# Reordering of the first phase's start-up work and of the scan-token reloads across the sync, tensor, scalar and vector queues

A Trainium2 kernel in raw Bass, reviewed for correctness before it was run.

## The reference

~~~python
import numpy as np
import jax
import jax.numpy as jnp
def _softmax(x, axis=-1):
    return jax.nn.softmax(x, axis=axis)
def _gelu(x):
    return jax.nn.gelu(x, approximate=True)
def _silu(x):
    return jax.nn.silu(x)
def _sigmoid(x):
    return jax.nn.sigmoid(x)
def _layernorm(x, axis=-1, eps=1e-05):
    m = jnp.mean(x, axis=axis, keepdims=True)
    v = jnp.var(x, axis=axis, keepdims=True)
    return (x - m) / jnp.sqrt(v + eps)
def _scatter_add(tgt, idx, src, axis=0):
    return tgt.at[idx].add(src)
def _segment_sum(src, seg, n):
    return jax.ops.segment_sum(src, seg, n)
kernel_name = 'mk_perceiver_d1_seqx_r4_2cc050'
def setup_inputs(seed: int=0):
    np.random.seed(seed)
    _w = jnp.asarray
    def _rec_inputs():
        import jax
        import jax.numpy as jnp
        _rk = jax.random.key(seed)
        x = 7.22e-05 + 1 * jax.random.normal(jax.random.fold_in(_rk, 1), (128, 32, 256), jnp.float32)
        _lenS = 32 - jax.random.randint(jax.random.fold_in(_rk, 7), (128,), 0, max(1, 32 // 4) + 1, jnp.int32)
        _lenS2 = 257 - jax.random.randint(jax.random.fold_in(_rk, 8), (128,), 0, max(1, 257 // 4) + 1, jnp.int32)
        _ctx_1024P = jax.random.normal(jax.random.fold_in(_rk, 11), (128, 16, 256), jnp.float32)
        _ctx_1024c = jax.random.dirichlet(jax.random.fold_in(_rk, 511), 0.3 * jnp.ones((16,), jnp.float32), (128, 257))
        _ctx_1024t = jnp.einsum('bsk,bkd->bsd', _ctx_1024c, _ctx_1024P)
        _ctx_1024t = _ctx_1024t * jax.lax.rsqrt(jnp.mean(jnp.square(_ctx_1024t)) + 1e-12) * 0.953939
        ctx_1024 = -0.000514642 + 1.00011 * (_ctx_1024t + 0.3 * jax.random.normal(jax.random.fold_in(_rk, 611), (128, 257, 256), jnp.float32))
        return (x, ctx_1024)
    x, ctx_1024 = _rec_inputs()
    def _L0_xattn_setup():
        import jax, jax.numpy as jnp
        import numpy as np
        B, L_ENC, L_DEC, D = (16, 128, 128, 256)
        key = jax.random.key(seed)
        k1, k2, k3, k4, k5, k6 = jax.random.split(key, 6)
        encoder_hc = jax.random.normal(k1, (B, L_ENC, D), dtype=jnp.float32)
        decoder_hq = jax.random.normal(k2, (B, L_DEC, D), dtype=jnp.float32)
        w_sim = jax.random.normal(k3, (3 * D,), dtype=jnp.float32) * 0.02
        b_sim = jax.random.normal(k4, (1,), dtype=jnp.float32) * 0.02
        W_qv = jax.random.normal(k5, (4 * D, D), dtype=jnp.float32) * 0.02
        b_qv = jax.random.normal(k6, (D,), dtype=jnp.float32) * 0.02
        return {'encoder_hc': encoder_hc, 'decoder_hq': decoder_hq, 'w_sim': w_sim, 'b_sim': b_sim, 'W_qv': W_qv, 'b_qv': b_qv}
    _L0_xattn_all = _L0_xattn_setup()
    _L0_xattn_in = {k: v for k, v in _L0_xattn_all.items() if k in ('w_sim', 'b_sim', 'W_qv', 'b_qv')}
    del _L0_xattn_all
    def _L0_attn_setup():
        import jax, jax.numpy as jnp
        import numpy as np
        LN_EPS = 1e-05
        key = jax.random.key(seed)
        ks = jax.random.split(key, 7)
        B, L, D, N = (8, 512, 256, 16)
        x = jax.random.normal(ks[0], (B, L, D), jnp.float32)
        A = jax.random.normal(ks[1], (D, N, N), jnp.float32) * (0.2 / np.sqrt(N))
        Bp = jax.random.normal(ks[2], (D, N), jnp.float32)
        Cp = jax.random.normal(ks[3], (D, N), jnp.float32)
        Dp = jax.random.normal(ks[4], (D,), jnp.float32)
        Wg = jax.random.normal(ks[5], (D, D), jnp.float32) / np.sqrt(D)
        bg = jnp.zeros((D,), jnp.float32)
        gamma = jnp.ones((D,), jnp.float32)
        beta = jnp.zeros((D,), jnp.float32)
        return dict(x=x, A=A, Bp=Bp, Cp=Cp, Dp=Dp, Wg=Wg, bg=bg, gamma=gamma, beta=beta)
    _L0_attn_all = _L0_attn_setup()
    _L0_attn_in = {k: v for k, v in _L0_attn_all.items() if k in ('A', 'Bp', 'Cp', 'Dp', 'Wg', 'bg', 'gamma', 'beta')}
    del _L0_attn_all
    def _L0_ffn_setup():
        import jax, jax.numpy as jnp
        import numpy as np
        def _bitlinear(x, w_latent):
            scale = jax.lax.stop_gradient(jnp.clip(jnp.mean(jnp.abs(w_latent), axis=1, keepdims=True), 1e-05, None))
            tern = jnp.clip(jnp.round(w_latent / scale), -1.0, 1.0)
            w = w_latent + jax.lax.stop_gradient(tern - w_latent)
            return x @ (w * scale).T
        key = jax.random.key(seed)
        ks = jax.random.split(key, 6)
        dim, hidden, rank = (256, 1024, 16)
        B, S = (4, 1024)
        x = jax.random.normal(ks[0], (B, S, dim), dtype=jnp.float32)
        w_fc = 0.02 * jax.random.normal(ks[1], (hidden, dim), dtype=jnp.float32)
        w_proj = 0.02 * jax.random.normal(ks[2], (dim, hidden), dtype=jnp.float32)
        u = 0.02 * jax.random.normal(ks[3], (hidden, rank), dtype=jnp.float32)
        v = 0.02 * jax.random.normal(ks[4], (rank, dim), dtype=jnp.float32)
        fast_b = jax.random.normal(ks[5], (rank, rank), dtype=jnp.float32)
        gate = jnp.float32(0.05)
        return {'x': x, 'fast_b': fast_b, 'w_fc': w_fc, 'w_proj': w_proj, 'u': u, 'v': v, 'gate': gate}
    _L0_ffn_all = _L0_ffn_setup()
    _L0_ffn_in = {k: v for k, v in _L0_ffn_all.items() if k in ('fast_b', 'w_fc', 'w_proj', 'u', 'v', 'gate')}
    del _L0_ffn_all
    return {'x': x, 'ctx_1024': ctx_1024, 'L0_xattn_w_sim': _L0_xattn_in['w_sim'], 'L0_xattn_b_sim': _L0_xattn_in['b_sim'], 'L0_xattn_W_qv': _L0_xattn_in['W_qv'], 'L0_xattn_b_qv': _L0_xattn_in['b_qv'], 'L0_attn_A': _L0_attn_in['A'], 'L0_attn_Bp': _L0_attn_in['Bp'], 'L0_attn_Cp': _L0_attn_in['Cp'], 'L0_attn_Dp': _L0_attn_in['Dp'], 'L0_attn_Wg': _L0_attn_in['Wg'], 'L0_attn_bg': _L0_attn_in['bg'], 'L0_attn_gamma': _L0_attn_in['gamma'], 'L0_attn_beta': _L0_attn_in['beta'], 'L0_ffn_fast_b': _L0_ffn_in['fast_b'], 'L0_ffn_w_fc': _L0_ffn_in['w_fc'], 'L0_ffn_w_proj': _L0_ffn_in['w_proj'], 'L0_ffn_u': _L0_ffn_in['u'], 'L0_ffn_v': _L0_ffn_in['v'], 'L0_ffn_gate': _L0_ffn_in['gate']}
def reference(x, ctx_1024, L0_xattn_w_sim, L0_xattn_b_sim, L0_xattn_W_qv, L0_xattn_b_qv, L0_attn_A, L0_attn_Bp, L0_attn_Cp, L0_attn_Dp, L0_attn_Wg, L0_attn_bg, L0_attn_gamma, L0_attn_beta, L0_ffn_fast_b, L0_ffn_w_fc, L0_ffn_w_proj, L0_ffn_u, L0_ffn_v, L0_ffn_gate):
    import jax
    import jax.numpy as jnp
    def _L0_xattn_ref(encoder_hc, decoder_hq, w_sim, b_sim, W_qv, b_qv):
        import jax, jax.numpy as jnp
        import numpy as np
        B, L_ENC, L_DEC, D = (16, 128, 128, 256)
        d = encoder_hc.shape[-1]
        w1, w2, w3 = (w_sim[:d], w_sim[d:2 * d], w_sim[2 * d:])
        Sim = (encoder_hc @ w1)[:, :, None] + (decoder_hq @ w2)[:, None, :] + jnp.einsum('bid,bjd->bij', encoder_hc * w3, decoder_hq) + b_sim[0]
        A = jax.nn.softmax(Sim, axis=2)
        hq_hat = jnp.einsum('bij,bjd->bid', A, decoder_hq)
        Batt = jax.nn.softmax(jnp.max(Sim, axis=2), axis=1)
        hc_bar = jnp.einsum('bi,bid->bd', Batt, encoder_hc)[:, None, :]
        hc_hat = jnp.broadcast_to(hc_bar, encoder_hc.shape)
        feats = jnp.concatenate([encoder_hc, hq_hat, encoder_hc * hq_hat, encoder_hc * hc_hat], axis=-1)
        hcq = feats @ W_qv + b_qv
        return hcq
    def _L0_attn_ref(x, A, Bp, Cp, Dp, Wg, bg, gamma, beta):
        import jax, jax.numpy as jnp
        import numpy as np
        LN_EPS = 1e-05
        gate = jax.nn.sigmoid(jnp.einsum('bld,ed->ble', x, Wg) + bg)
        xg = x * gate
        Bsz, L, D = xg.shape
        N = A.shape[-1]
        def step(s, xt):
            s = jnp.einsum('bdn,dnm->bdm', s, A) + xt[..., None] * Bp
            y = jnp.einsum('bdn,dn->bd', s, Cp) + Dp * xt
            return (s, y)
        s0 = jnp.zeros((Bsz, D, N), xg.dtype)
        _, ys = jax.lax.scan(step, s0, jnp.moveaxis(xg, 1, 0))
        y = jnp.moveaxis(ys, 0, 1) + xg
        mu = jnp.mean(y, axis=-1, keepdims=True)
        var = jnp.var(y, axis=-1, keepdims=True)
        return (y - mu) * jax.lax.rsqrt(var + LN_EPS) * gamma + beta
    def _L0_ffn_ref(x, fast_b, w_fc, w_proj, u, v, gate):
        import jax, jax.numpy as jnp
        import numpy as np
        def _bitlinear(x, w_latent):
            scale = jax.lax.stop_gradient(jnp.clip(jnp.mean(jnp.abs(w_latent), axis=1, keepdims=True), 1e-05, None))
            tern = jnp.clip(jnp.round(w_latent / scale), -1.0, 1.0)
            w = w_latent + jax.lax.stop_gradient(tern - w_latent)
            return x @ (w * scale).T
        h = _bitlinear(x, w_fc) + gate * (x @ v.T @ fast_b.T @ u.T)
        r = jnp.maximum(h, 0.0)
        return _bitlinear(r * r, w_proj)
    x = x + _L0_xattn_ref(_layernorm(x, axis=-1), ctx_1024, L0_xattn_w_sim, L0_xattn_b_sim, L0_xattn_W_qv, L0_xattn_b_qv)
    x = x + _L0_attn_ref(_layernorm(x, axis=-1), L0_attn_A, L0_attn_Bp, L0_attn_Cp, L0_attn_Dp, L0_attn_Wg, L0_attn_bg, L0_attn_gamma, L0_attn_beta)
    x = x + _L0_ffn_ref(_layernorm(x, axis=-1), L0_ffn_fast_b, L0_ffn_w_fc, L0_ffn_w_proj, L0_ffn_u, L0_ffn_v, L0_ffn_gate)
    return x
_drawn_inputs = setup_inputs
def setup_inputs(seed=0):
    import zlib
    import numpy as np
    out = dict(_drawn_inputs(seed))
    spreads = {'L0_attn_bg': (0.0, 0.337), 'L0_attn_gamma': (1.0, 0.2), 'L0_attn_beta': (0.0, 0.1)}
    factors = {'L0_xattn_b_qv': 2.827,
     'L0_ffn_fast_b': 8.0,
     'L0_ffn_w_fc': 2.922,
     'L0_ffn_u': 8.0,
     'L0_ffn_v': 8.0}
    for name, (base, spread) in spreads.items():
        noise = np.random.default_rng([zlib.crc32(name.encode()), seed]).standard_normal(out[name].shape)
        drawn = base * np.exp(spread * noise) if base else spread * noise
        out[name] = jnp.asarray(drawn.astype(out[name].dtype))
    for name, factor in factors.items():
        out[name] = (out[name] * factor).astype(out[name].dtype)
    return out
~~~

## The kernel before

This version passed the check below.

Parts that the change does not touch are left out, as marked.

~~~python
from contextlib import ExitStack
import numpy as np
import concourse.bass as bass
from concourse import mybir
F32 = mybir.dt.float32
F32R = mybir.dt.float32r
ALU = mybir.AluOpType
ACT = mybir.ActivationFunctionType
AX = mybir.AxisListType
P = 128
EPS = 1e-5
def at_least(eng, sem, count):
    if isinstance(count, int) and count <= 0:
        return
    eng.wait_ge(sem, count)
def known(eng, count):
    return count if isinstance(count, int) else eng.snap(eng.to_reg(count))
def own_waits(eng, ident_made):
    eng.wait_ge(ident_made, 2)
def perceiver_layer(nc, x, ctx, w_sim, b_sim, W_qv, b_qv, A, Bp, Cp, Dp, Wg, bg, gamma, beta,
                    fast_b, w_fc, w_proj, u, v, gate, out):
    BATCH, L, D = x.shape
    J = ctx.shape[1]
    JT = (J - 1) // P
    KD = D // P
    NB = P // L
    GROUPS = BATCH // NB
    N = A.shape[1]
    HID = w_fc.shape[0]
    MT = HID // P
    RANK = u.shape[1]
    CQ = D // NB
    CH = 4
    TOK = CH * P
    CHUNKS = GROUPS // CH
    LAG = L - 1
# ... lines 37 to 39 left out
    gated_dram = nc.dram_tensor("gated_tokens", [BATCH * L, D], F32, kind="Internal").ap()
    scan_dram = nc.dram_tensor("scan_tokens", [BATCH * L, D], F32, kind="Internal").ap()
    SHIFTS = 8
    impulse_dram = nc.dram_tensor("impulse", [D, SHIFTS, 2 * L], F32, kind="Internal").ap()
# ... lines 44 to 47 left out
    with ExitStack() as whole:
        def sb(name, shape, dt=F32, scope=whole):
            return scope.enter_context(nc.sbuf_tensor(name, shape, dt))
        def ps(name, scope, shape=(P, 512)):
            return scope.enter_context(nc.psum_tensor(name, list(shape), F32))
        def sem(name):
            return whole.enter_context(nc.semaphore(name))
# ... lines 55 to 109 left out
        with ExitStack() as one:
# ... lines 111 to 113 left out
            SQUARES = KD * N * N
# ... lines 115 to 183 left out
            end_loaded = [sem(f"end_loaded{p}") for p in range(2)]
            gated_stored = [sem(f"gated_stored{p}") for p in range(2)]
            masks_made = sem("masks_made")
            zeroed = sem("zeroed")
            wg_turned = sem("wg_turned")
            wgT_ready = sem("wgT_ready")
            ends_turned = sem("ends_turned")
            endsT_ready = sem("endsT_ready")
            bn1_done, mv1_done, ve1_done, rstd1_done = (sem(n) for n in ("bn1_done", "mv1_done", "ve1_done", "rstd1_done"))
            bn2_done, mv2_done, ve2_done, rstd2_done = (sem(n) for n in ("bn2_done", "mv2_done", "ve2_done", "rstd2_done"))
# ... lines 194 to 239 left out
            CONSTS = 4
            LATE = 7
            STATE_LOADS = 4
            STEPS = 2
            STATE_START = 2
            STATE_END = STATE_START + L // STEPS
            FIRST = 4
# ... lines 247 to 258 left out
            def stages(base, k):
                g = base + k
                if isinstance(g, int):
                    return g, g % 2, g < GROUPS, 1 <= g <= GROUPS, g >= 2
                return g, k, True, True, True
            def min_groups(g):
                return min(g, GROUPS) if isinstance(g, int) else g
            def sixteen(base, k, back):
                if isinstance(base, int):
                    return 16 * ((base + k - back) // 2 + 1)
                return base * 8 + 16 * ((k - back) // 2 + 1)
            block = one.enter_context(nc.Block())
            @block.sync
            def _(sp):
# ... lines 273 to 284 left out
                load_ctx(0, 0)
                sp.dma_start(ends[:, :], ctx[:, J - 1, :]).then_inc(consts_loaded, 16)
                sp.dma_start(w23[:, :, :], bass.AP(tensor=w_sim.tensor, offset=D, ap=[[1, P], [D, 2], [P, KD]]),
                             allow_slow_non_contiguous=True).then_inc(consts_loaded, 16)
                sp.dma_start(w1_all[:, :], everywhere(w_sim[0:D])).then_inc(consts_loaded, 16)
                sp.dma_start(bsim_all[:, :], everywhere(b_sim)).then_inc(consts_loaded, 16)
                load_end(0, 0)
                load_x(1, 1)
                load_ctx(1, 1)
                load_end(1, 1)
                sp.dma_start(wqv[:, :, :], W_qv.rearrange("(k p) n -> p k n", p=P)).then_inc(late_loaded, 16)
                sp.dma_start(wg_in[:, :, :], Wg.rearrange("(k p) n -> p k n", p=P)).then_inc(late_loaded, 16)
                sp.dma_start(bqv_all[:, :], everywhere(b_qv)).then_inc(late_loaded, 16)
                sp.dma_start(bg_all[:, :], everywhere(bg)).then_inc(late_loaded, 16)
                sp.dma_start(beta_all[:, :], everywhere(beta)).then_inc(late_loaded, 16)
                sp.dma_start(gamma_all[:, :], everywhere(gamma)).then_inc(late_loaded, 16)
                sp.dma_start(d_sb[:, :], Dp.rearrange("(k p) -> p k", p=P),
                             allow_slow_non_contiguous=True).then_inc(late_loaded, 16)
                sp.dma_start(a_sb[:, :, :], A.rearrange("(k p) n m -> p k (n m)", p=P)).then_inc(states_in, 16)
                sp.dma_start(v_new[:, :, :], Bp.rearrange("(k p) n -> p k n", p=P)).then_inc(states_in, 16)
                sp.dma_start(states[:, :, 0, :], Bp.rearrange("(k p) n -> p k n", p=P)).then_inc(states_in, 16)
                sp.dma_start(c_sb[:, :, :], Cp.rearrange("(k p) n -> p k n", p=P)).then_inc(states_in, 16)
                def scan_load(first_group, groups):
                    for q in range(NB):
                        rows = gated_dram[bass.ds(first_group * P, groups * P), :]
# ... lines 310 to 313 left out
                def step(base, k, _):
                    g, p, has_a, has_b, has_c = stages(base, k)
                    inside = not isinstance(g, int)
                    if inside or g + 2 < GROUPS:
                        at_least(sp, hc_ready, g + 1)
                        load_x(g + 2, p)
                        at_least(sp, attended, g + 1)
                        load_ctx(g + 2, p)
                        at_least(sp, hq_ready, g + 1)
                        load_end(g + 2, p)
                    if has_c:
                        at_least(sp, gated_ready, g - 1)
                        sp.dma_start(gated_dram[bass.ds((g - 2) * P, P), :], gated[p][:, :]
                                     ).then_inc(gated_stored[p], 16)
                for i in range(2):
                    step(i, 0, ())
                def body(base):
                    step(base, 0, ())
                    step(base, 1, ())
                    sp.wait_ge(gated_stored[0], base * 8)
                    sp.wait_ge(gated_stored[1], base * 8)
                    scan_load(base - 2, 2)
                body(2)
                with sp.Fori(FIRST // 2, STATE_END // 2) as pair:
                    body(pair * 2)
                sp.wait_ge(impulse_ready, 1)
                for c in range(KD):
                    sp.dma_start(impulse_dram[c * P:(c + 1) * P, :, :],
                                 impulse[:, c, :].unsqueeze(1).broadcast_to([P, SHIFTS, 2 * L])).then_inc(impulse_stored, 16)
                with sp.Fori(STATE_END // 2, GROUPS // 2 - 1) as pair:
                    body(pair * 2)
                sp.wait_ge(impulse_stored, 16 * KD)
                sp.wait_ge(zeroed, FIRST)
                def toeplitz_load(q):
                    for first in range(0, L, SHIFTS):
                        src = bass.AP(tensor=impulse_dram.tensor, offset=q * CQ * SHIFTS * 2 * L + LAG - first,
                                      ap=[[2 * L - 1, SHIFTS], [SHIFTS * 2 * L, CQ], [1, L]])
                        sp.dma_start(toeplitz[q * L + first:q * L + first + SHIFTS, :, q * L:(q + 1) * L], src
                                     ).then_inc(toeplitz_loaded, 16)
                sp.dma_start(fc_in[:, :, :], w_fc.rearrange("(m p) d -> p m d", p=P)).then_inc(fc_loaded, 16)
                toeplitz_load(0)
                for i in range(GROUPS - 2, GROUPS, 2):
                    step(i, 0, ())
                    sp.dma_start(proj_in[:, :, :], w_proj.rearrange("(k p) h -> p k h", p=P)).then_inc(proj_loaded, 16)
                    toeplitz_load(1)
                    step(i + 1, 0, ())
                    toeplitz_load(2)
                    toeplitz_load(3)
                    sp.wait_ge(gated_stored[0], i * 8)
                    sp.wait_ge(gated_stored[1], i * 8)
                    scan_load(i - 2, 2)
                for i in range(GROUPS, GROUPS + 2):
                    step(i, 0, ())
                    sp.wait_ge(gated_stored[i % 2], 16 * (GROUPS // 2))
                    scan_load(i - 2, 1)
            @block.tensor
            def _(pe):
                pe.wait_ge(ident_made, 2)
                def turn_context(g, p, b):
                    at_least(pe, ctxT_copied, g * 4 + b - 1)
                    for c in range(KD):
                        for t in range(JT):
                            mm = pe.transpose(turn_ps[b % 2][:, (c * JT + t) * P:(c * JT + t + 1) * P],
                                              ctxn[p][:, b, t, c * P:(c + 1) * P], ident[:, :])
                    mm.then_inc(ctx_turned, 1)
                def step(base, k, _):
                    g, p, has_a, has_b, has_c = stages(base, k)
                    o = 1 - p
                    if has_a or has_b:
                        at_least(pe, side_copied, g)
                        if has_a:
                            at_least(pe, hc_ready, g + 1)
                            for c in range(KD):
                                mm = pe.transpose(side_ps[:, c * P:(c + 1) * P], hc[p][:, c * P:(c + 1) * P], ident[:, :])
                        if has_b:
                            at_least(pe, prob_ready, g)
                            for t in range(JT):
                                mm = pe.transpose(side_ps[:, 256 + t * P:256 + (t + 1) * P],
                                                  prob[o][:, t * P:(t + 1) * P], ident[:, :])
                        mm.then_inc(side_turned, 1)
                    if has_b:
                        at_least(pe, pick_ready, g)
                        at_least(pe, gate_in_ready, g - 2)
                        pe.matmul(gate_ps[:, 256:256 + D], pick[:, :], hc[o][:, :], start=True, stop=True
                                  ).then_inc(pooled, 1)
                    if has_a:
                        at_least(pe, ctx_loaded[p], sixteen(base, k, 0))
                        turn_context(g, p, 0)
                        turn_context(g, p, 1)
                    if has_b:
                        at_least(pe, side_copied, g + 1)
                        at_least(pe, hq_ready, g - 1)
                        for t in range(JT):
                            for b in range(NB):
                                mm = pe.matmul(att_ps[b * L:(b + 1) * L, 0:D], hc_probT[p][:, 1, t, b * L:(b + 1) * L],
                                               ctxn[o][:, b, t, :], start=(t == 0), stop=(t == JT - 1))
                        mm.then_inc(attended, 1)
                    if has_a:
                        turn_context(g, p, 2)
                        turn_context(g, p, 3)
                    if has_c:
                        at_least(pe, z_ready, g - 1)
                        at_least(pe, x1_ready, g - 1)
                        for c in range(KD):
                            mm = pe.transpose(qv_ps[:, 256 + c * P:256 + (c + 1) * P], z[:, c * P:(c + 1) * P],
                                              ident[:, :])
                        mm.then_inc(z_turned, 1)
                    if has_b:
                        if isinstance(g, int) and g == 1:
                            pe.wait_ge(endsT_ready, 1)
                        at_least(pe, hqbT_ready, g - 1)
                        for i, (part, ready) in enumerate(((hb, hb_ready), (hq, hq_ready))):
                            at_least(pe, ready, g)
                            for c in range(KD):
                                mm = pe.transpose(feat_ps[:, ((1 - i) * KD + c) * P:((1 - i) * KD + c + 1) * P],
                                                  part[:, c * P:(c + 1) * P], ident[:, :])
                        mm.then_inc(hqb_turned, 1)
                    if has_a:
# ... lines 432 to 438 left out
                                mm = pe.matmul(score_ps[b * L:(b + 1) * L, 0:J], hcwT[:, c, b * L:(b + 1) * L],
                                               ctxT[:, b, c, :], start=(c == 0), stop=(c == KD - 1))
                        mm.then_inc(scored, 1)
                    if has_c:
                        at_least(pe, zT_ready, g - 1)
                        at_least(pe, hb_ready, min_groups(g))
                        for c in range(KD):
                            mm = pe.matmul(gate_ps[:, 0:D], zT[:, c, :], wgT[:, c, :], start=(c == 0), stop=(c == KD - 1))
                        mm.then_inc(gate_summed, 1)
                    if has_b:
                        if has_c:
                            at_least(pe, zT_ready, g - 1)
                        feats = (hc_probT[o][:, 0], hqbT[:, 1], hqbT[:, 0], hcqT)
                        rows = (0, 3, 1, 2)
                        for f in range(4):
                            if f == 1:
                                at_least(pe, hqbT_ready, g)
                            if f == 3:
                                at_least(pe, hcqT_ready, g)
                            for c in range(KD):
                                mm = pe.matmul(qv_ps[:, 0:D], feats[f][:, c, :], wqv[:, rows[f] * KD + c, :],
                                               start=(f == 0 and c == 0), stop=(f == 3 and c == KD - 1))
                        mm.then_inc(projected, 1)
                    if isinstance(g, int) and g == 0:
                        pe.wait_ge(late_loaded, 16 * LATE)
                        for e in range(KD):
                            for c in range(KD):
                                mm = pe.transpose(gate_ps[:, (c * KD + e) * P:(c * KD + e + 1) * P],
                                                  wg_in[:, e, c * P:(c + 1) * P], ident[:, :])
                        mm.then_inc(wg_turned, 1)
                        pe.wait_ge(wgT_ready, 1)
                pe.wait_ge(consts_loaded, 16 * CONSTS)
                for c in range(KD):
                    mm = pe.transpose(feat_ps[:, c * P:(c + 1) * P], ends[:, c * P:(c + 1) * P], ident[:, :])
                mm.then_inc(ends_turned, 1)
                software_pipeline(pe, step, lambda: None)
            @block.scalar
            def _(act):
                act.wait_ge(ends_turned, 1)
                act.copy(endsT[:, :, :], feat_ps[:, 0:KD * BATCH].rearrange("p (k b) -> p k b", k=KD)).then_inc(endsT_ready, 1)
                act.wait_ge(consts_loaded, 16 * CONSTS)
                def step(base, k, _):
                    g, p, has_a, has_b, has_c = stages(base, k)
                    o = 1 - p
                    if has_a or has_b:
                        at_least(act, side_turned, g + 1)
                        at_least(act, projected, g - 1)
                        at_least(act, hcqT_ready, g - 1)
                        at_least(act, attended, g - 2)
                        first, last = (0 if has_a else 1), (2 if has_b else 1)
                        act.copy(hc_probT[p][:, first:last, :, :],
                                 side_ps[:, first * 256:last * 256].rearrange("p (f k t) -> p f k t", f=last - first, k=2)
                                 ).then_inc(side_copied, 1)
                    if has_a:
                        at_least(act, scored, g)
                        for b in range(NB):
                            at_least(act, ctx_turned, g * 4 + b + 1)
                            act.copy(ctxT[:, b, :, 0:J - 1], turn_ps[b % 2][:, :].rearrange("p (k j) -> p k j", k=KD)
                                     ).then_inc(ctxT_copied, 1)
                            if b == 1:
                                at_least(act, side_copied, g + 1)
                                for c in range(KD):
                                    ins = act.activation(hcwT[:, c, :], hc_probT[p][:, 0, c, :], ACT.Identity,
                                                         bias=w23[:, 0, c:c + 1], scale=w23[:, 1, c:c + 1])
                                ins.then_inc(hcwT_ready, 1)
                    if has_c:
                        at_least(act, z_turned, g - 1)
                        at_least(act, gate_summed, g - 2)
                        act.copy(zT[:, :, :], qv_ps[:, 256:256 + D].rearrange("p (k t) -> p k t", k=KD)).then_inc(zT_ready, 1)
                    if has_b:
                        at_least(act, hqb_turned, g)
                        at_least(act, projected, g - 1)
                        at_least(act, hcqT_ready, g - 1)
                        act.copy(hqbT[:, :, :, :], feat_ps[:, :].rearrange("p (f k t) -> p f k t", f=2, k=KD)
                                 ).then_inc(hqbT_ready, 1)
                    if has_a:
                        at_least(act, neg_max_ready, g + 1)
                        at_least(act, scored, g + 1)
                        at_least(act, side_turned, g)
                        at_least(act, hq_ready, g - 1)
                        at_least(act, row_rec_ready, g)
                        act.activation(prob[p][:, :], score_ps[:, 0:J], ACT.Exp, bias=neg_max[:, 0:1],
                                       accum_out=row_sum[:, 0:1]).then_inc(exp_done, 1)
                    if has_c:
                        at_least(act, gate_in_ready, g - 1)
                        at_least(act, gated_ready, g - 2)
                        act.activation(gate_th[:, :], gate_in[:, :], ACT.Tanh, scale=0.5).then_inc(tanh_done, 1)
                    if has_a:
                        at_least(act, neg_top_ready, g + 1)
                        at_least(act, pick_ready, g)
                        act.activation(top_e[:, :], best[:, :], ACT.Exp, bias=neg_top[:, 0:1])
                        at_least(act, top_done, g)
                        act.activation(top_eT[:, :], bestT[:, :], ACT.Exp, bias=neg_top[:, 0:1],
                                       accum_out=top_sum[:, 0:1]).then_inc(top_done, 1)
                    if isinstance(g, int) and g == 0:
                        act.wait_ge(wg_turned, 1)
                        act.copy(wgT[:, :, :], gate_ps[:, :].rearrange("p (k e) -> p k e", k=KD)).then_inc(wgT_ready, 1)
                software_pipeline(act, step, lambda: None)
            @block.gpsimd
            def _(pool):
                pool.memset(ident[:, :], 0.0).then_inc(ident_made, 1)
                pool.memset(neg_half[:, :], -0.5)
                pool.memset(same_batch[:, :], 0.0).then_inc(masks_made, 1)
                pool.wait_ge(ident_made, 1)
                pool.affine_select(out=ident[:, :], in_=ident[:, :], compare_op=ALU.not_equal, fill=1.0, base=0,
                                   pattern=[[-1, P]], channel_multiplier=1).then_inc(ident_made, 1)
                pool.wait_ge(masks_made, 1)
                pool.wait_ge(ident_made, 2)
                for b in range(NB):
# ... lines 548 to 559 left out
                def step(base, k, state_steps):
                    g, p, has_a, has_b, has_c = stages(base, k)
                    inside = not isinstance(g, int)
                    if has_a:
                        if not inside and g == 0:
                            pool.wait_ge(endsT_ready, 1)
                        at_least(pool, scored, g)
                        pool.tensor_copy(ctxT[:, :, :, J - 1],
                                         endsT[:, :, bass.ds(g * NB, NB)].rearrange("p k b -> p b k")
                                         ).then_inc(end_placed, 1)
                    if has_c:
                        at_least(pool, z_ready, g - 2)
                        inverse_deviation(rstd2[:, :], ve2[:, :], ve2_done, rstd2_done, g - 1)
                    if not inside and g == STATE_START:
                        pool.wait_ge(states_in, 16 * STATE_LOADS)
                    for s in state_steps:
                        state_product((base - STATE_START + k) * STEPS + s)
                        if s == 0:
                            break
                    if inside or g + 1 < GROUPS:
                        at_least(pool, hc_ready, g + 1)
                        inverse_deviation(rstd1[:, :], ve1[:, :], ve1_done, rstd1_done, g + 2)
# ... lines 582 to 585 left out
                    for s in list(state_steps)[1:]:
                        state_product((base - STATE_START + k) * STEPS + s)
                    if not inside and g == 0:
                        pool.wait_ge(late_loaded, 16 * LATE)
                        add_bqv(0)
                    if inside or g + 1 < GROUPS:
                        add_bqv(g + 1)
                    if not inside and g < FIRST:
                        part = CQ // FIRST
                        pool.memset(toeplitz[:, g * part:(g + 1) * part, :], 0.0).then_inc(zeroed, 1)
# ... lines 596 to 603 left out
            def _(dve):
# ... lines 605 to 615 left out
                    at_least(dve, rstd1_done, count)
                    dve.tensor_scalar(ve1[:, :], mv1[:, 1:2], EPS, None, ALU.add).then_inc(ve1_done, 1)
                def normalise1(g, p, count):
                    at_least(dve, rstd1_done, count + 1)
                    at_least(dve, pooled, count - 1)
                    at_least(dve, hb_ready, count - 1)
                    at_least(dve, side_turned, count - 1)
                    at_least(dve, dot_done, count)
                    at_least(dve, s1_ready, count)
                    dve.tensor_scalar(hc[p][:, :], resid[:, bass.ds(g, 1), :].rearrange("p a d -> p (a d)"),
                                      mv1[:, 0:1], rstd1[:, 0:1], ALU.subtract, ALU.mult).then_inc(hc_ready, 1)
                    at_least(dve, hc_ready, count + 1)
                    dve.tensor_tensor_reduce(out=dots[:, :], in0=hc[p][:, :], in1=w1_all[:, :], scale=1.0, scalar=0.0,
                                             op0=ALU.mult, op1=ALU.add, accum_out=s1_dot[:, :]).then_inc(dot_done, 1)
                    at_least(dve, dot_done, count + 1)
                    at_least(dve, best_ready, count - 1)
                    dve.tensor_scalar(s1_b[p][:, :], s1_dot[:, :], bsim_all[:, 0:1], None, ALU.add).then_inc(s1_ready, 1)
                def state_sum(count):
                    at_least(dve, v_next_ready, count + 1)
                    at_least(dve, state_kept, count)
                    dve.tensor_reduce(v_new[:, :, :], v_next[:, :, :, :], AX.X, ALU.add).then_inc(v_new_ready, 1)
                def state_keep(count):
                    at_least(dve, v_new_ready, count + 1)
                    dve.tensor_copy(states[:, :, bass.ds(count + 1, 1), :].rearrange("p k a n -> p k (a n)"),
                                    v_new[:, :, :]).then_inc(state_kept, 1)
                def step(base, k, state_steps):
                    g, p, has_a, has_b, has_c = stages(base, k)
                    inside = not isinstance(g, int)
                    o = 1 - p
                    if isinstance(g, int) and g == STATE_START:
                        dve.wait_ge(late_loaded, 16 * LATE)
                        dve.wait_ge(states_in, 16 * STATE_LOADS)
                    if has_c:
# ... lines 649 to 664 left out
                    if has_b:
                        at_least(dve, pooled, g)
                        at_least(dve, hqb_turned, g - 1)
                        dve.tensor_tensor(hb[:, :], gate_ps[:, 256:256 + D], hc[o][:, :], ALU.mult).then_inc(hb_ready, 1)
                    if has_c:
                        at_least(dve, rstd2_done, g - 1)
                        at_least(dve, z_turned, g - 2)
                        at_least(dve, gated_ready, g - 2)
                        dve.tensor_scalar(z[:, :], r, mv2[:, 0:1], rstd2[:, 0:1], ALU.subtract, ALU.mult
                                          ).then_inc(z_ready, 1)
                    if inside or g + 1 < GROUPS:
                        at_least(dve, x_loaded[o], sixteen(base, k, -1))
                        layer_norm1(g + 1, o, g + 1)
# ... lines 678 to 683 left out
                    for s in list(state_steps)[:1]:
                        state_sum((base - STATE_START + k) * STEPS + s)
                    if inside or g + 1 < GROUPS:
                        normalise1(g + 1, o, g + 1)
                    if has_a:
# ... lines 689 to 710 left out
                    if has_c:
                        at_least(dve, gate_summed, g - 1)
                        at_least(dve, tanh_done, g - 2)
                        dve.tensor_tensor(gate_in[:, :], gate_ps[:, 0:D], bg_all[:, :], ALU.add).then_inc(gate_in_ready, 1)
                    if has_a:
                        at_least(dve, exp_done, g + 1)
# ... lines 717 to 723 left out
                    if has_c:
                        at_least(dve, tanh_done, g - 1)
                        at_least(dve, gated_stored[p], sixteen(base, k, 4))
                        dve.scalar_tensor_tensor(out=gated[p][:, :], in0=gate_th[:, :], scalar=1.0, in1=z[:, :],
                                                 op0=ALU.add, op1=ALU.mult).then_inc(gated_ready, 1)
# ... lines 729 to 736 left out
                    for s in list(state_steps)[1:]:
                        state_keep((base - STATE_START + k) * STEPS + s)
                    if isinstance(g, int) and g == GROUPS:
                        magnitudes(dve, fc_scale[:, :], fc_in[:, :, :], fc_loaded)
                def impulse_response():
                    dve.wait_ge(state_kept, L)
                    w = states[:, :, 0:L, :]
                    dve.tensor_tensor(w, w, c_sb[:, :, :].unsqueeze(2).broadcast_to([P, KD, L, N]), ALU.mult).then_inc(imp_dot, 1)
                    dve.wait_ge(imp_dot, 1)
                    dve.wait_ge(zeroed, FIRST)
                    dve.tensor_reduce(impulse[:, :, LAG:LAG + L], w, AX.X, ALU.add).then_inc(imp_sum, 1)
                    dve.wait_ge(imp_sum, 1)
                    dve.scalar_tensor_tensor(out=impulse[:, :, LAG], in0=d_sb[:, :], scalar=1.0, in1=impulse[:, :, LAG],
                                             op0=ALU.add, op1=ALU.add).then_inc(imp_first, 1)
                    dve.wait_ge(imp_first, 1)
                    dve.tensor_scalar(impulse[:, :, LAG:LAG + L], impulse[:, :, LAG:LAG + L], 0.5, None, ALU.mult).then_inc(impulse_ready, 1)
                dve.wait_ge(x_loaded[0], 16)
                layer_norm1(0, 0, 0)
                dve.wait_ge(consts_loaded, 16 * CONSTS)
                normalise1(0, 0, 0)
                dve.wait_ge(masks_made, 2)
                software_pipeline(dve, step, impulse_response)
                scales(dve, fc_scale[:, :], D, slice(0, MT), 1)
                for i in range(MT):
                    ternary(dve, i, 1)
        with ExitStack() as two:
            u_in = sb("u_in", [P, MT, RANK], scope=two)
            v_in = sb("v_in", [RANK, D], scope=two)
            fbT = sb("fbT", [RANK, RANK], scope=two)
            gate_all = sb("gate_all", [P, 1], scope=two)
            u_scaled = sb("u_scaled", [P, MT, RANK], scope=two)
# ... lines 768 to 784 left out
            BANK = 4
            W_LOADS = 4
            SCANS = CQ // BANK
            TURNS = 2 * MT * KD // BANK + MT // BANK
            block = two.enter_context(nc.Block())
            @block.sync
            def _(sp):
# ... lines 792 to 808 left out
                sp.dma_start(y_second[:, :, :], scan_dram[TOK:2 * TOK, :].rearrange("(r p) d -> p r d", p=P)
                             ).then_inc(y_second_loaded, 16)
                store_scan(2 * CH * NB, BATCH - 2 * CH * NB, y_stored3)
            @block.gpsimd
            def _(pool):
# ... lines 814 to 816 left out
            def _(pe):
# ... lines 818 to 834 left out
                for c in range(KD):
                    for m in range(MT):
                        if m % BANK == 0:
                            at_least(pe, w_copied, turn - 1)
                        mm = pe.transpose(wturn_ps[turn % 2][:, (m % BANK) * P:(m % BANK + 1) * P],
                                          fc_in[:, m, c * P:(c + 1) * P], ident[:, :])
                        if m % BANK == BANK - 1:
                            mm.then_inc(w_turned, 1)
                            turn += 1
                pe.wait_ge(ternary_done, MT + KD)
                for m in range(0, MT, 2):
                    at_least(pe, w_copied, turn - 1)
                    for i in range(2):
                        for c in range(KD):
                            mm = pe.transpose(wturn_ps[turn % 2][:, (i * KD + c) * P:(i * KD + c + 1) * P],
                                              proj_in[:, c, (m + i) * P:(m + i + 1) * P], ident[:, :])
                    mm.then_inc(w_turned, 1)
                    turn += 1
                pe.wait_ge(u_done, 1)
                for m in range(MT):
                    if m % BANK == 0:
                        at_least(pe, w_copied, turn - 1)
                    mm = pe.transpose(wturn_ps[turn % 2][:, (m % BANK) * P:(m % BANK + 1) * P],
                                      u_parts[:, m, :, :, :].rearrange("p q h r -> p (q h r)"), ident[:, :])
                    if m % BANK == BANK - 1:
                        mm.then_inc(w_turned, 1)
                        turn += 1
            @block.scalar
            def _(act):
                for bank in range(SCANS):
                    act.wait_ge(scanned, bank + 1)
                    act.copy(scan_x[:, :, bank * BANK:(bank + 1) * BANK].rearrange("p b j -> p j b"),
                             scan_ps[bank % 4][:, :].rearrange("p (j b) -> p j b", j=BANK)).then_inc(scan_copied, 1)
                turn = 0
                for c in range(KD):
                    for half in range(MT // BANK):
                        act.wait_ge(w_turned, turn + 1)
                        act.copy(fc_T[:, c, half * 512:(half + 1) * 512], wturn_ps[turn % 2][:, :]).then_inc(w_copied, 1)
                        turn += 1
                for m in range(0, MT, 2):
                    act.wait_ge(w_turned, turn + 1)
                    act.copy(proj_T[:, m:m + 2, :].rearrange("p m d -> p (m d)"), wturn_ps[turn % 2][:, :]).then_inc(w_copied, 1)
                    turn += 1
                for half in range(MT // BANK):
                    act.wait_ge(w_turned, turn + 1)
                    act.copy(low_out[:, half * 512:(half + 1) * 512], wturn_ps[turn % 2][:, :]).then_inc(w_copied, 1)
                    turn += 1
                assert turn == TURNS
# ... lines 883 to 919 left out
        with ExitStack() as three:
# ... lines 921 to 925 left out
            SQ = 4
# ... lines 927 to 966 left out
            BEHIND = 3
# ... lines 968 to 1071 left out
            def _(act):
# ... lines 1073 to 1084 left out
                def low_rank_hi(c):
                    at_least(act, lr_summed, c + 1)
                    at_least(act, lr_done, c)
                    act.copy(lr_hi[:, :], lr_ps[:, :]).then_inc(lr_hi_done, 1)
                def relu_tile(c, m):
                    at_least(act, fc_summed, tile(c, m) + 1)
# ... lines 1091 to 1278 left out
_INS = ['x', 'ctx_1024', 'L0_xattn_w_sim', 'L0_xattn_b_sim', 'L0_xattn_W_qv', 'L0_xattn_b_qv', 'L0_attn_A',
        'L0_attn_Bp', 'L0_attn_Cp', 'L0_attn_Dp', 'L0_attn_Wg', 'L0_attn_bg', 'L0_attn_gamma', 'L0_attn_beta',
        'L0_ffn_fast_b', 'L0_ffn_w_fc', 'L0_ffn_w_proj', 'L0_ffn_u', 'L0_ffn_v', 'L0_ffn_gate']
def kernel(**inputs):
# ... lines 1283 to 1286 left out
    for name in _INS:
# ... lines 1288 to 1291 left out
        args.append(nc.dram_tensor(f"in_{name}", a.shape, mybir.dt.from_np(a.dtype), kind="ExternalInput").ap())
    shape = inputs['x'].shape
    args.append(nc.dram_tensor("out_0", shape, F32, kind="ExternalOutput").ap())
# ... lines 1295 to 1298 left out
~~~

## The change

The first group should start sooner, so the setup that it does not need at once is moved off its critical path. The `ends` transpose now sits inside step 0, between the context transposes. The `Wg` transpose and its copy to `wgT` move from step 0 to step 1. On the vector engine the wait for the constants comes after the first normalised tile has been written. On the sync queue each pair of gated groups except the last (28 and 29) is read back from DRAM one step later than before, so that the queue does not stall on a store it has only just issued.

~~~diff
--- before.py
+++ after.py
@@ -326,14 +326,17 @@
                         sp.dma_start(gated_dram[bass.ds((g - 2) * P, P), :], gated[p][:, :]
                                      ).then_inc(gated_stored[p], 16)
                 for i in range(2):
                     step(i, 0, ())
+                def scan_load_pair(base):
+                    sp.wait_ge(gated_stored[0], base * 8 - 16)
+                    sp.wait_ge(gated_stored[1], base * 8 - 16)
+                    scan_load(base - 4, 2)
                 def body(base):
                     step(base, 0, ())
+                    if not isinstance(base, int) or base >= 4:
+                        scan_load_pair(base)
                     step(base, 1, ())
-                    sp.wait_ge(gated_stored[0], base * 8)
-                    sp.wait_ge(gated_stored[1], base * 8)
-                    scan_load(base - 2, 2)
                 body(2)
                 with sp.Fori(FIRST // 2, STATE_END // 2) as pair:
                     body(pair * 2)
                 sp.wait_ge(impulse_ready, 1)
@@ -355,14 +358,13 @@
                 for i in range(GROUPS - 2, GROUPS, 2):
                     step(i, 0, ())
                     sp.dma_start(proj_in[:, :, :], w_proj.rearrange("(k p) h -> p k h", p=P)).then_inc(proj_loaded, 16)
                     toeplitz_load(1)
+                    scan_load_pair(i)
                     step(i + 1, 0, ())
+                    scan_load_pair(i + 2)
                     toeplitz_load(2)
                     toeplitz_load(3)
-                    sp.wait_ge(gated_stored[0], i * 8)
-                    sp.wait_ge(gated_stored[1], i * 8)
-                    scan_load(i - 2, 2)
                 for i in range(GROUPS, GROUPS + 2):
                     step(i, 0, ())
                     sp.wait_ge(gated_stored[i % 2], 16 * (GROUPS // 2))
                     scan_load(i - 2, 1)
@@ -393,14 +395,21 @@
                         mm.then_inc(side_turned, 1)
                     if has_b:
                         at_least(pe, pick_ready, g)
                         at_least(pe, gate_in_ready, g - 2)
+                        if isinstance(g, int) and g == 2:
+                            pe.wait_ge(wgT_ready, 1)
                         pe.matmul(gate_ps[:, 256:256 + D], pick[:, :], hc[o][:, :], start=True, stop=True
                                   ).then_inc(pooled, 1)
                     if has_a:
                         at_least(pe, ctx_loaded[p], sixteen(base, k, 0))
                         turn_context(g, p, 0)
                         turn_context(g, p, 1)
+                        if isinstance(g, int) and g == 0:
+                            pe.wait_ge(consts_loaded, 16 * CONSTS)
+                            for c in range(KD):
+                                mm = pe.transpose(feat_ps[:, c * P:(c + 1) * P], ends[:, c * P:(c + 1) * P], ident[:, :])
+                            mm.then_inc(ends_turned, 1)
                     if has_b:
                         at_least(pe, side_copied, g + 1)
                         at_least(pe, hq_ready, g - 1)
                         for t in range(JT):
@@ -447,8 +456,15 @@
                         mm.then_inc(gate_summed, 1)
                     if has_b:
                         if has_c:
                             at_least(pe, zT_ready, g - 1)
+                        if isinstance(g, int) and g == 1:
+                            pe.wait_ge(late_loaded, 16 * LATE)
+                            for e in range(KD):
+                                for c in range(KD):
+                                    mm = pe.transpose(gate_ps[:, (c * KD + e) * P:(c * KD + e + 1) * P],
+                                                      wg_in[:, e, c * P:(c + 1) * P], ident[:, :])
+                            mm.then_inc(wg_turned, 1)
                         feats = (hc_probT[o][:, 0], hqbT[:, 1], hqbT[:, 0], hcqT)
                         rows = (0, 3, 1, 2)
                         for f in range(4):
                             if f == 1:
@@ -458,26 +474,11 @@
                             for c in range(KD):
                                 mm = pe.matmul(qv_ps[:, 0:D], feats[f][:, c, :], wqv[:, rows[f] * KD + c, :],
                                                start=(f == 0 and c == 0), stop=(f == 3 and c == KD - 1))
                         mm.then_inc(projected, 1)
-                    if isinstance(g, int) and g == 0:
-                        pe.wait_ge(late_loaded, 16 * LATE)
-                        for e in range(KD):
-                            for c in range(KD):
-                                mm = pe.transpose(gate_ps[:, (c * KD + e) * P:(c * KD + e + 1) * P],
-                                                  wg_in[:, e, c * P:(c + 1) * P], ident[:, :])
-                        mm.then_inc(wg_turned, 1)
-                        pe.wait_ge(wgT_ready, 1)
-                pe.wait_ge(consts_loaded, 16 * CONSTS)
-                for c in range(KD):
-                    mm = pe.transpose(feat_ps[:, c * P:(c + 1) * P], ends[:, c * P:(c + 1) * P], ident[:, :])
-                mm.then_inc(ends_turned, 1)
                 software_pipeline(pe, step, lambda: None)
             @block.scalar
             def _(act):
-                act.wait_ge(ends_turned, 1)
-                act.copy(endsT[:, :, :], feat_ps[:, 0:KD * BATCH].rearrange("p (k b) -> p k b", k=KD)).then_inc(endsT_ready, 1)
-                act.wait_ge(consts_loaded, 16 * CONSTS)
                 def step(base, k, _):
                     g, p, has_a, has_b, has_c = stages(base, k)
                     o = 1 - p
                     if has_a or has_b:
@@ -495,8 +496,13 @@
                             at_least(act, ctx_turned, g * 4 + b + 1)
                             act.copy(ctxT[:, b, :, 0:J - 1], turn_ps[b % 2][:, :].rearrange("p (k j) -> p k j", k=KD)
                                      ).then_inc(ctxT_copied, 1)
                             if b == 1:
+                                if isinstance(g, int) and g == 0:
+                                    act.wait_ge(ends_turned, 1)
+                                    act.copy(endsT[:, :, :], feat_ps[:, 0:KD * BATCH].rearrange("p (k b) -> p k b", k=KD)
+                                             ).then_inc(endsT_ready, 1)
+                                    act.wait_ge(consts_loaded, 16 * CONSTS)
                                 at_least(act, side_copied, g + 1)
                                 for c in range(KD):
                                     ins = act.activation(hcwT[:, c, :], hc_probT[p][:, 0, c, :], ACT.Identity,
                                                          bias=w23[:, 0, c:c + 1], scale=w23[:, 1, c:c + 1])
@@ -510,8 +516,11 @@
                         at_least(act, projected, g - 1)
                         at_least(act, hcqT_ready, g - 1)
                         act.copy(hqbT[:, :, :, :], feat_ps[:, :].rearrange("p (f k t) -> p f k t", f=2, k=KD)
                                  ).then_inc(hqbT_ready, 1)
+                    if isinstance(g, int) and g == 1:
+                        act.wait_ge(wg_turned, 1)
+                        act.copy(wgT[:, :, :], gate_ps[:, :].rearrange("p (k e) -> p k e", k=KD)).then_inc(wgT_ready, 1)
                     if has_a:
                         at_least(act, neg_max_ready, g + 1)
                         at_least(act, scored, g + 1)
                         at_least(act, side_turned, g)
@@ -529,11 +538,8 @@
                         act.activation(top_e[:, :], best[:, :], ACT.Exp, bias=neg_top[:, 0:1])
                         at_least(act, top_done, g)
                         act.activation(top_eT[:, :], bestT[:, :], ACT.Exp, bias=neg_top[:, 0:1],
                                        accum_out=top_sum[:, 0:1]).then_inc(top_done, 1)
-                    if isinstance(g, int) and g == 0:
-                        act.wait_ge(wg_turned, 1)
-                        act.copy(wgT[:, :, :], gate_ps[:, :].rearrange("p (k e) -> p k e", k=KD)).then_inc(wgT_ready, 1)
                 software_pipeline(act, step, lambda: None)
             @block.gpsimd
             def _(pool):
                 pool.memset(ident[:, :], 0.0).then_inc(ident_made, 1)
@@ -624,8 +630,10 @@
                     at_least(dve, s1_ready, count)
                     dve.tensor_scalar(hc[p][:, :], resid[:, bass.ds(g, 1), :].rearrange("p a d -> p (a d)"),
                                       mv1[:, 0:1], rstd1[:, 0:1], ALU.subtract, ALU.mult).then_inc(hc_ready, 1)
                     at_least(dve, hc_ready, count + 1)
+                    if isinstance(g, int) and g == 0:
+                        dve.wait_ge(consts_loaded, 16 * CONSTS)
                     dve.tensor_tensor_reduce(out=dots[:, :], in0=hc[p][:, :], in1=w1_all[:, :], scale=1.0, scalar=0.0,
                                              op0=ALU.mult, op1=ALU.add, accum_out=s1_dot[:, :]).then_inc(dot_done, 1)
                     at_least(dve, dot_done, count + 1)
                     at_least(dve, best_ready, count - 1)
@@ -751,9 +759,8 @@
                     dve.wait_ge(imp_first, 1)
                     dve.tensor_scalar(impulse[:, :, LAG:LAG + L], impulse[:, :, LAG:LAG + L], 0.5, None, ALU.mult).then_inc(impulse_ready, 1)
                 dve.wait_ge(x_loaded[0], 16)
                 layer_norm1(0, 0, 0)
-                dve.wait_ge(consts_loaded, 16 * CONSTS)
                 normalise1(0, 0, 0)
                 dve.wait_ge(masks_made, 2)
                 software_pipeline(dve, step, impulse_response)
                 scales(dve, fc_scale[:, :], D, slice(0, MT), 1)
~~~

## The check

The check is the build for the chip, then a run in the instruction-level simulator with its race detector on. The run must end, and the outputs must be finite and agree with the reference within bounds. The ways it can end:

A. it passes
B. a data race: two accesses to the same memory (SBUF, PSUM or DRAM) that nothing orders, a PSUM bank conflict among them
C. a semaphore race: a wait that different increments can meet, or an increment or clear that is not ordered with a wait and can change what the wait sees
D. deadlock or hang: instructions wait on each other for ever, whether the build finds the cycle, the simulator stops, or the run times out
E. NaN or inf turns up in an output or on the way
F. wrong values: finite, but they differ from the reference by more than the check allows
G. a read of memory that was never written or still holds another tile's data, or an access out of bounds
H. the build refuses the kernel: no space, an operand or instruction that the hardware rules do not allow, or a check of the builder such as low-precision accumulation
I. the chip stops the program with an error

## The review, before the run

Constants used: GROUPS = 32, KD = 2, CONSTS = 4, LATE = 7, FIRST = 4, STATE_END = 18. Steps 0 to 3 must be static, since existing code tests `g == STATE_START` and `g < FIRST` on integers. The new `g == 0`, `g == 1` and `g == 2` branches are therefore emitted.

**Scan reload, least trusted.** `scan_load_pair(base)` runs after `step(base, 0)`, which has just issued the store of group base-2 on `gated_stored[0]`. It then waits for `base * 8 - 16` on that semaphore while this store is in flight. Two stores in flight on one DMA semaphore would make such a wait ambiguous, as the Trainium skill's page "DMA: Bandwidth & Descriptors" warns.
- They are not both in flight. The store waits for `gated_ready >= g - 1`.
- The vector engine's write of `gated[p]` first waits for `gated_stored[p] >= sixteen(base, k, 4)`, which is 8·base-16 at k = 0.
- The older store has therefore completed before the newer one is issued, and sync already inherits that order.
- On `gated_stored[1]` the stores issued so far come from steps 3 to base-1. That is base/2-1 stores, exactly base·8-16.

**Coverage.**
- `body(2)` skips the reload.
- Bases 4 to 16 load groups 0 to 13, and bases 18 to 28 load groups 14 to 25.
- `scan_load_pair(30)` waits for 224 and loads 26 and 27.
- `scan_load_pair(32)`, after step 31, waits for 240 (15 stores on each semaphore) and loads 28 and 29.
- The tail loads 30 and 31 after 256.
- There are 15 paired and 2 single loads, as before, so later totals on the scan semaphore hold. DRAM rows being read and rows being stored are disjoint.

**`feat_ps` and `endsT`.** PE writes columns 0 to 255 in step 0 and raises `ends_turned`. ACT copies them and raises `endsT_ready`. PE next writes the bank in step 1, behind the existing `pe.wait_ge(endsT_ready, 1)`. Pool reads `endsT` after its own wait.

**Start-up deadlock.**
- PE's order is side transpose, context 0, context 1, `ends`, context 2, context 3.
- ACT's order is side copy, context copies 0 and 1, `endsT`, `hcwT`, context copies 2 and 3.
- Contexts 2 and 3 need `ctxT_copied` at 1 and 2, both raised before ACT waits for `ends_turned`.
- Pool now waits for `endsT_ready`, which depends on `hc_ready >= 1` and so on the first `rstd1`. The in-step call has count g + 2, so count 1 must come before the pipeline. That call is in code not shown, but no other place fits.

**`gate_ps`.** In step 1 the pooled product takes columns 256 to 511, and the `Wg` transposes later overwrite all 512.
- The vector engine reads the pooled half before raising `hb_ready`. PE waits `at_least(pe, ready, g)` for `hb` in the feature transposes, ahead of the `Wg` transposes.
- ACT reads the bank after `wg_turned`. PE's next write is the step 2 pooled matmul, behind the new `pe.wait_ge(wgT_ready, 1)`. No bank access overlaps.
- The first use of `wgT` is the gate matmul in step 2, after that same wait.

**ACT waiting on `wg_turned` in step 1.** Between `hqb_turned` and the `Wg` transposes PE only scores group 1. That needs context copies and `hcwT` already issued by ACT in this step, the pool's end column, and step 0 results. The exponential of group 1 comes later, so there is no cycle.

**Loads.** `wqv` is first read in step 1's projection, after the moved `late_loaded` wait of 112. `w23` is read on ACT after its `consts_loaded` wait of 64. `w1_all` and `bsim_all` are read on the vector engine after the wait moved inside `normalise1`. The `hc` write before it uses only `resid`, `mv1` and `rstd1`. All of these waits are for full totals.

**Other.** The single-use semaphores still rise once each. Arithmetic, shapes and dtypes are unchanged. `base * 8 - 16` and `base - 4` are the same kind of loop expression as before, and their smallest values are 16 and 0.

Chances: A 88%, B 4%, C 3%, D 3%, E 0.3%, F 0.7%, G 0.5%, H 0.4%, I 0.1%.

Forecast: A.

## The result

The version passed the check.

## Which parts matter

Each of these was run through the same check:

- the change without its part at lines 330 to 364 (from `def body(base):`) of the kernel before: passed the check
- the change without its part at lines 451 to 473 (from `feats = (hc_probT[o][:, 0], hqbT[:, 1], hqbT[:, 0], hcqT)`) of the kernel before: failed with a data race ("PsumBankConflict: PSUM bank conflict (core 0): Activation READ(feat_ps) and the earlier PE WRITE(feat_ps) both use PSUM bank 5, partitions 0-31, and nothing orders them: the earlier instruction is PE instruction #14 and engine Activation is only synchronized with PE instructions through #12. Two engines may not access one 2048-byte PSUM bank within the same 32-partition quadrant at the same time, reads included and whether or not their bytes overlap (here partitions 0-127 on PE and 0-127 on Activation): the bank is one single-ported RAM per partition and")
- the change without its part at lines 477 to 499 (from `act.wait_ge(ends_turned, 1)`) of the kernel before: passed the check

## Why

**`feat_ps` and `endsT`.** `ends_turned` rises once, after the two `ends` transposes in step 0. ACT waits `act.wait_ge(ends_turned, 1)` before it copies the bank. PE next writes the bank in step 1, behind `pe.wait_ge(endsT_ready, 1)`.

The run without the part at lines 451 to 473 shows how little it takes to break this. That version keeps the old `ends` transposes before the pipeline and also has the new ones in step 0. `ends_turned` then reaches 1 before step 0, so ACT's wait says nothing about the second pair.

Counting only transposes from 1, the old pair is 1 and 2, the side transposes 3 and 4, context 0 is 5 to 8, context 1 is 9 to 12, and the repeated pair is 13 and 14. On that count the message fits. ACT was synchronised through #12 by its `ctx_turned` wait, and #14 is the last repeated write of `feat_ps`.

That version also keeps `pe.wait_ge(wgT_ready, 1)` at the end of step 0, while ACT's copy to `wgT` stands in step 1, behind a `side_turned` that PE raises only in its own step 1. By reading, this would hang, but the bank conflict was reported first.

**ACT's place for the copy.** The run without the part at lines 477 to 499 passed. There ACT copies `endsT` before its first step. PE still reaches `ends_turned`, because contexts 0 and 1 ask for `ctxT_copied` at -1 and 0, which is no wait. PE first needs ACT at context 2, after the `ends` transposes. The place inside `b == 1` is therefore not needed for correctness.

If the PE transposes stood after context 2 and ACT's copy stayed before its first step, the two would wait for each other: PE at context 2 for `ctxT_copied`, and ACT ahead of its context copies for `ends_turned`. Not run.

**`gate_ps` in step 1.** PE writes the pooled half, and the vector engine reads it and raises `hb_ready`. PE waits for that in the feature transposes, before the `Wg` transposes overwrite the bank. ACT copies after `wg_turned`. The next PE write, in step 2, stands behind the new `pe.wait_ge(wgT_ready, 1)`. No run removed that wait alone. Later ACT work that step 2 depends on may already imply it, so whether it is needed is open.

**`wqv`.** Its first read is the projection of step 1. The moved `pe.wait_ge(late_loaded, 16 * LATE)` comes before `feats`, and 112 is the total of the seven late loads. Placed after the projection, it would no longer order that read on PE's own queue. Pool also waits for `late_loaded` in step 0, before it places the end column of group 1, so whether the read would then be unordered is open. Not run.

**Vector constants.** The wait in `normalise1` precedes the first read of `w1_all`, and `bsim_all` is read after it.

**Scan reload.** The run without the part at lines 330 to 364 passed, so the old and the new positions both pass the check.
- In the new one, `scan_load_pair(base)` runs after `step(base, 0)`, except the call with base 32, which runs after step 31 and finds 240 issued on both semaphores. `gated_stored[1]` then has base/2-1 stores issued, exactly `base * 8 - 16`.
- `gated_stored[0]`, except at base 32, has one more store issued. It was issued only after `gated_ready`, and the write behind that had waited for the older stores.
- Had the threshold stayed at `base * 8`, sync would wait on `gated_stored[1]` for a store that it issues itself later, in `step(base, 1)`, and would stop. Not run.

The evidence does not say whether any of the moves saves time. It does not test the PE move of the `ends` transposes, the step 2 wait or the vector wait one by one.

## On a chip

A simulator pass does not show the real timing of the DRAM stores and reloads, nor whether the earlier start saves time; the first matters because, by the Trainium skill's DMA page, two transfers in flight on one semaphore make an intermediate count ambiguous, and nothing shown bears on the second. The code answers the DMA point by having the older store complete before the newer one on `gated_stored[0]` is issued.

## The review in hindsight

The forecast was right. The deciding step was the hand-over of `feat_ps` and `gate_ps` between PE, the vector engine and ACT, together with the line that "the single-use semaphores still rise once each". The run without the part at lines 451 to 473 breaks exactly that property, since `ends_turned` would rise twice, and it fails with a bank conflict on `feat_ps`.

The start-up ordering was also worked out correctly: contexts 2 and 3 ask only for copies that ACT makes before it waits for `ends_turned`.

The place marked least trusted was the scan reload. Its counts hold, but the one failing run shows a narrow place at the `ends` transposes and their single `ends_turned`. The review rightly treated that bank as safe, and did not say what a second raise would do.

## What to carry to other kernels

When one-time setup moves from before a loop into its first trip, check that the old producer is gone and that its semaphore still rises exactly once. A wait for 1 is met by the first raise and orders nothing about a second write of the same PSUM bank made after that raise. When a wait moves earlier on the queue that issues the awaited DMAs, recount how many have been issued at that point and lower the threshold to match. Then check that what is read behind the wait is covered by the lower threshold, as `scan_load(base - 4, 2)` replaced `scan_load(base - 2, 2)` here, and that no later DMA in flight on the same semaphore can fill the count.
